# A change to a kernel

A Trainium2 kernel in raw Bass. Each change is traced through the code before it is run; then its result is given, and at the end why.

## The inputs

The reference program's inputs, by name, type and shape:

~~~text
x: float32 [3125, 128]
src: int32 [100000]
dst: int32 [100000]
edge_type_200: int32 [100000]
edge_weight1: float32 [100000, 1]
L0_gnn_V1: float32 [8, 128, 128]
L0_gnn_comp1: float32 [200, 8]
L0_gnn_loop1: float32 [128, 128]
L0_gnn_bias1: float32 [128]
L0_gnn_V2: float32 [8, 128, 128]
L0_gnn_comp2: float32 [200, 8]
L0_gnn_loop2: float32 [128, 128]
L0_gnn_bias2: float32 [128]
L1_gnn_W1: float32 [128, 128]
L1_gnn_b1: float32 [128]
L1_gnn_W2: float32 [128, 128]
L1_gnn_b2: float32 [128]
~~~

## The kernel

This version passes the check below. Parts that the changes do not touch are left out, as marked.

~~~python
from contextlib import ExitStack
import concourse.bass as bass
import numpy as np
from concourse import mybir
ALU = mybir.AluOpType
ACT = mybir.ActivationFunctionType
AX = mybir.AxisListType
F32, F16, BF16, I32 = mybir.dt.float32, mybir.dt.float16, mybir.dt.bfloat16, mybir.dt.int32
P = 128
N, D, E, R, NB = 3125, 128, 100000, 200, 8
GROUPS = -(-N // P)
LAST_ROWS = N - (GROUPS - 1) * P
TILES = 784
RAW = 7
# ... lines 15 to 20 stand in the diff
RING = 4 * CHUNK
CHUNKS = TILES // CHUNK
SRC_BLOCKS = GROUPS
AW = SRC_BLOCKS * WIN
ET = 8
ET_CHUNKS = TILES // ET
RH = R // 2
PAD_DST = 4000
EPS = 1e-5
def after(eng, sem, value):
    if isinstance(value, int) and value <= 0:
        return
    eng.wait_ge(sem, value)
def is_group(g, number):
    return isinstance(g, int) and g == number
class Chain:
    def __init__(self, eng, sem, base=0):
        self.eng, self.sem, self.at, self.count = eng, sem, base, 0
    def link(self, ins):
        self.at, self.count = self.at + 1, self.count + 1
        ins.then_inc(self.sem, 1)
        self.eng.wait_ge(self.sem, self.at)
def semaphore(nc, t, ctx, name):
    if t.second_branch and t.numbers:
        return ctx.enter_context(nc.semaphore(name, num=t.numbers.pop()))
    made = ctx.enter_context(nc.semaphore(name))
    if t.first_branch:
        t.numbers.append(made.num)
    return made
def flat(ap):
    return ap.rearrange("p a b -> p (a b)")
def one(ap, g):
    if isinstance(g, int):
        return ap[:, g, :]
    return ap[:, bass.ds(g, 1), :].rearrange("p a b -> p (a b)")
def prepare(nc, io, t):
    x, src, dst, norm = io["x"], io["src"], io["dst"], io["edge_weight1"]
    with ExitStack() as ctx:
        sb = lambda n, s, d: ctx.enter_context(nc.sbuf_tensor("pre_" + n, s, d))
        sem = lambda n: ctx.enter_context(nc.semaphore("pre_" + n))
        raw_src, raw_dst = sb("raw_src", [P, RAW, P], I32), sb("raw_dst", [P, RAW, P], I32)
# ... lines 62 to 68 stand in the diff
        before = sb("before", [P, RAW, WINDOWS], BF16)
        va, vb = sb("va", [P, RAW, WINDOWS], F32), sb("vb", [P, RAW, WINDOWS], F32)
        vc = sb("vc", [P, RAW, WINDOWS], F32)
        first = sb("first", [P, WINDOWS], F32)
        r1, r2 = sb("r1", [P, WINDOWS], F32), sb("r2", [P, WINDOWS], F32)
        bad, bad2 = sb("bad", [P, 1], F32), sb("bad2", [P, 1], F32)
        pos_f = sb("pos_f", [P, WINDOWS, 8], F32)
        ones_bf = sb("ones_bf", [P, P], BF16)
        ia, ib, dst_i = sb("ia", [P, TILES], I32), sb("ib", [P, TILES], I32), sb("dst_i", [P, TILES], I32)
        fa, fb = sb("fa", [P, TILES], F32), sb("fb", [P, TILES], F32)
        comp = sb("comp", [RH, 2, 2 * NB], F32)
        rest = sb("rest", [RH, 2, 2 * NB], F32)
        ps = lambda n: ctx.enter_context(nc.psum_tensor("pre_" + n, [P, 512], F32))
# ... lines 82 to 96 stand in the diff
            eng.dma_start(raw[0:rows, RAW - 1, :], flat_dram[full:full + rows * P].rearrange("(q e) -> q e", e=P)).then_inc(done, 16)
# ... lines 98 to 108 stand in the diff
                sp.dma_start(t.W[i][:, :], io[name]).then_inc(w_in, 16)
            for i, name in enumerate(("L0_gnn_bias1", "L0_gnn_bias2")):
# ... lines 111 to 131 stand in the diff
            g.memset(t.X[:, GROUPS - 1, :], 0.0).then_inc(pads_set, 1)
            g.memset(raw_src[:, RAW - 1, :], 0).then_inc(pads_set, 1)
            g.memset(raw_dst[:, RAW - 1, :], PAD_DST).then_inc(pads_set, 1)
            g.memset(raw_norm[:, RAW - 1, :], 0.0).then_inc(pads_set, 1)
            g.memset(t.ident[:, :], 0.0).then_inc(consts_set, 1)
            g.memset(t.ones[:, :], 1.0).then_inc(consts_set, 1)
            g.memset(ones_bf[:, :], 1.0).then_inc(consts_set, 1)
            g.memset(t.ones16[:, :], 1.0).then_inc(consts_set, 1)
            pool.wait_ge(consts_set, 4)
            g.affine_select(out=t.ident[:, :], in_=t.ident[:, :], compare_op=ALU.not_equal, fill=1.0, base=0,
                            pattern=[[-1, P]], channel_multiplier=1).then_inc(consts_set, 1)
            io_ = lambda out, pattern, base=0, cm=0: g.iota(out, pattern=pattern, base=base, channel_multiplier=cm,
                                                           allow_small_or_imprecise_dtypes=True).then_inc(consts_set, 1)
            io_(win_lo[:, :], [[WIN, WINDOWS]])
            io_(tile_id[:, :], [[P, RAW]], cm=1)
            io_(ring_lo[:, :], [[CHUNK, WINDOWS // 4], [0, 4]], base=-CHUNK)
            io_(kk[:, :], [[1, 8]])
            io_(t.neg_win[:, :], [[-WIN, WINDOWS]])
            io_(t.win512[:, :], [[512, WINDOWS]])
            io_(t.iota16[:, :], [[1, WIN]])
            io_(t.iota400[:, :], [[1, AW]])
# ... lines 153 to 171 stand in the diff
            turn(raw_norm, ps_norm, norm_t)
            pe.wait_ge(bad_ready, 1)
            m.matmul(ps_bad[:, 0:1], t.ones[:, :], bad[:, :], start=True, stop=True).then_inc(bad_done, 1)
        @block.vector
# ... lines 176 to 198 stand in the diff
            dve.wait_ge(consts_set, 16)
            wide = [P, RAW, WINDOWS]
            v.tensor_tensor(before[:, :, :], t_max[:, :].unsqueeze(2).to_broadcast(wide),
                            win_lo[:, :].unsqueeze(1).to_broadcast(wide), ALU.is_lt).then_inc(before_ready, 1)
            k.link(v.scalar_tensor_tensor(out=va[:, :, :], in0=win_lo[:, :].unsqueeze(1).to_broadcast(wide), scalar=float(WIN),
                                          in1=t_min[:, :].unsqueeze(2).to_broadcast(wide), op0=ALU.add, op1=ALU.is_gt))
            dve.wait_ge(before_ready, 1)
            k.link(v.tensor_tensor(va[:, :, :], va[:, :, :], before[:, :, :], ALU.subtract))
            dve.wait_ge(first_done, 1)
            k.link(v.tensor_scalar(first[:, :], ps_first[:, 0:WINDOWS], float(TILES - SPAN), None, ALU.min))
            k.link(v.tensor_tensor(vb[:, :, :], first[:, :].unsqueeze(1).to_broadcast(wide),
                                   tile_id[:, :].unsqueeze(2).to_broadcast(wide), ALU.subtract))
            k.link(v.tensor_scalar(vc[:, :, :], vb[:, :, :], 0.0, None, ALU.is_gt))
            k.link(v.scalar_tensor_tensor(out=vc[:, :, :], in0=vb[:, :, :], scalar=float(1 - SPAN), in1=vc[:, :, :],
                                          op0=ALU.is_lt, op1=ALU.add))
            k.link(v.tensor_tensor(va[:, :, :], va[:, :, :], vc[:, :, :], ALU.mult))
            k.link(v.tensor_reduce(bad[:, :], va[:, :, :], AX.XY, ALU.add))
            k.link(v.tensor_tensor(r1[:, :], first[:, :], ring_lo[:, :], ALU.is_lt))
            k.link(v.scalar_tensor_tensor(out=r2[:, :], in0=first[:, :], scalar=float(SPAN - 3 * CHUNK), in1=ring_lo[:, :],
                                          op0=ALU.add, op1=ALU.is_gt))
            k.link(v.tensor_tensor(r1[:, :], r1[:, :], r2[:, :], ALU.add))
            k.link(v.tensor_reduce(bad2[:, :], r1[:, :], AX.X, ALU.add))
            v.tensor_tensor(bad[:, :], bad[:, :], bad2[:, :], ALU.add).then_inc(bad_ready, 1)
            k.link(v.tensor_tensor(pos_f[:, :, :], first[:, :].unsqueeze(2).to_broadcast([P, WINDOWS, 8]),
                                   kk[:, :].unsqueeze(1).to_broadcast([P, WINDOWS, 8]), ALU.add))
# ... lines 224 to 240 stand in the diff
            k.link(v.tensor_copy(fa[:, :], ib[:, :]))
            k.link(v.tensor_single_scalar(ia[:, :], dst_i[:, :], WIN - 1, ALU.bitwise_and))
            k.link(v.tensor_copy(fb[:, :], ia[:, :]))
            k.link(v.tensor_scalar(t.key[:, :], t.dst[:, :], 32.0, None, ALU.mult))
            k.link(v.scalar_tensor_tensor(out=t.key[:, :], in0=fa[:, :], scalar=16.0, in1=t.key[:, :], op0=ALU.mult, op1=ALU.add))
            k.link(v.scalar_tensor_tensor(out=t.key[:, :], in0=fb[:, :], scalar=-31.0, in1=t.key[:, :], op0=ALU.mult, op1=ALU.add))
            dve.wait_ge(comp_in, 64)
            k.link(v.tensor_copy(t.comp[:, 0, :, :], comp[:, :, :]))
            k.link(v.tensor_tensor(rest[:, :, :], comp[:, :, :], t.comp[:, 0, :, :], ALU.subtract))
            k.link(v.tensor_copy(t.comp[:, 1, :, :], rest[:, :, :]))
            k.link(v.tensor_tensor(rest[:, :, :], rest[:, :, :], t.comp[:, 1, :, :], ALU.subtract))
            k.link(v.tensor_copy(t.comp[:, 2, :, :], rest[:, :, :]))
            dve.wait_ge(bad_done, 1)
            k.link(v.tensor_scalar(t.slow[:, :], ps_bad[0:1, 0:1], 0.0, None, ALU.is_gt))
class Coefficients:
    def __init__(self, nc, io, t, ctx, name):
        self.nc, self.io, self.t = nc, io, t
        sem = lambda n: semaphore(nc, t, ctx, f"{name}_{n}")
        self.etype = ctx.enter_context(nc.sbuf_tensor(f"{name}_types", [RH, 2, ET * P], I32))
        self.onehot = ctx.enter_context(nc.sbuf_tensor(f"{name}_onehot", [RH, 2, 2, ET * P], BF16))
        self.ps = ctx.enter_context(nc.psum_tensor(f"{name}_ps", [P, 512], F32))
        self.etype_in = [sem("types_in0"), sem("types_in1")]
        self.onehot_ready, self.product_done, self.coef_ready = sem("onehot_ready"), sem("product_done"), sem("coef_ready")
    def load(self, eng, m, s):
        after(eng, self.onehot_ready, m - 1)
        count = ET * P if not isinstance(m, int) else min(ET * P, E - m * ET * P)
        rows = self.io["edge_type_200"].rearrange("(a n) -> a n", a=1)
        eng.dma_start(self.etype[:, s, 0:count], rows[:, bass.ds(m * ET * P, count)].to_broadcast([RH, count]))\
           .then_inc(self.etype_in[s], 16)
    def make_onehot(self, eng, m, half_m, s):
        after(eng, self.product_done, m - 1)
        eng.wait_ge(self.etype_in[s], (half_m + 1) * 16)
        for h in range(2):
            ins = self.nc.vector.tensor_scalar(self.onehot[:, s, h, :], self.etype[:, s, :], self.t.type_id[0:RH, h:h + 1],
                                               None, ALU.is_equal)
        ins.then_inc(self.onehot_ready, 1)
    def multiply(self, eng, m, s):
        after(eng, self.coef_ready, m)
        eng.wait_ge(self.onehot_ready, m + 1)
        for e in range(ET):
            for h in range(2):
                for part in range(3):
                    ins = self.nc.tensor.matmul(self.ps[:, e * 2 * NB:(e + 1) * 2 * NB], self.onehot[:, s, h, e * P:(e + 1) * P],
                                                self.t.comp[:, part, h, :], start=(h == 0 and part == 0),
                                                stop=(h == 1 and part == 2))
        ins.then_inc(self.product_done, 1)
    def scale(self, eng, m):
        eng.wait_ge(self.product_done, m + 1)
        for l in range(2):
            ins = self.nc.vector.tensor_tensor(self.t.coef[l][:, bass.ds(m * ET, ET), :],
                                               self.ps[:, 0:ET * 2 * NB].rearrange("p (e l b) -> p l e b", l=2, b=NB)[:, l, :, :],
                                               self.t.norm[:, bass.ds(m * ET, ET)].unsqueeze(2).to_broadcast([P, ET, NB]), ALU.mult)
        ins.then_inc(self.coef_ready, 1)
class Finish:
    def __init__(self, nc, t, ctx, name, layer):
        self.nc, self.t, self.layer = nc, t, layer
        sb = lambda n, s, d: ctx.enter_context(nc.sbuf_tensor(f"{name}_{n}", s, d))
        sem = lambda n: semaphore(nc, t, ctx, f"{name}_{n}")
        self.sem_passed = sem("passed")
        self.ZT = sb("ZT", [P, NB, P], F32)
        self.h_stage, self.hT = sb("h_stage", [P, P], F32), sb("hT", [P, P], F32)
        self.ps_h = ctx.enter_context(nc.psum_tensor(f"{name}_ps_h", [P, 512], F32))
        self.ps_o = ctx.enter_context(nc.psum_tensor(f"{name}_ps_o", [P, 512], F32))
        self.staged, self.turned, self.hT_ready = sem("staged"), sem("turned"), sem("hT_ready")
        self.out_done, self.h_new, self.rows_out = sem("out_done"), sem("h_new"), sem("rows_out")
        if layer == 1:
            self.xs, self.hn, self.r = sb("xs", [P, P], F32), sb("hn", [P, P], F32), sb("r", [P, P], F32)
            self.hp, self.parts, self.hnT = sb("hp", [P, P], F32), sb("parts", [P, 3, P], BF16), sb("hnT", [P, P], F32)
            self.stats, self.mv, self.roots = sb("stats", [P, 6], F32), sb("mv", [P, 2], F32), sb("roots", [P, 2], F32)
            self.xs_ready, self.xs_kept, self.var_ready, self.sd_ready = sem("xs_ready"), sem("xs_kept"), sem("var_ready"), sem("sd_ready")
# ... lines 311 to 313 left out
    def hold(self, act, sem, value):
        if isinstance(value, int) and value <= 0:
            return
        act.wait_ge(sem, value)
        act.sem_inc(self.sem_passed, 1)
    def act_stage(self, act, g):
        self.hold(act, self.turned, g)
        self.nc.scalar.activation(self.h_stage[:, :], one(self.t.H, g), ACT.Copy).then_inc(self.staged, 1)
# ... lines 322 to 328 left out
    def pe_out(self, pe, g):
# ... lines 330 to 332 left out
        for b in range(NB):
# ... lines 334 to 343 left out
    def act_relu(self, act, g, rows_dram):
        self.hold(act, self.out_done, g + 1)
        self.nc.scalar.activation(one(self.t.H, g), self.ps_o[:, 0:P], ACT.Relu).then_inc(self.h_new, 1)
        self.hold(act, self.h_new, g + 1)
        act.dma_start(rows_dram[bass.ds(g * P, P), :], one(self.t.H, g)).then_inc(self.rows_out, 16)
    def act_x(self, act, g):
        self.hold(act, self.xs_ready, g + 1)
        self.nc.scalar.activation(one(self.t.X, g), self.xs[:, :], ACT.Copy).then_inc(self.xs_kept, 1)
        self.hold(act, self.var_ready, g + 1)
        self.nc.scalar.activation(self.roots[:, :], self.roots[:, :], ACT.Sqrt).then_inc(self.sd_ready, 1)
    def act_hnT(self, act, g):
        self.hold(act, self.w1_done, g)
        self.hold(act, self.hn_turned, g + 1)
        self.nc.scalar.activation(self.hnT[:, :], self.ps_h[:, P:2 * P], ACT.Copy).then_inc(self.hnT_ready, 1)
    def act_parts(self, act, g, rows_dram=None):
        t, s = self.t, self.nc.scalar
        self.hold(act, self.parts_ready, g + 1)
        s.activation(one(t.HP[0], g), self.hp[:, :], ACT.Copy).then_inc(self.parts_kept, 1)
        out = t.S[0][:, bass.ds(g, 1), :, :].rearrange("p a b c -> p (a b) c")
        s.activation(out, self.parts[:, :, :], ACT.Copy).then_inc(self.parts_kept, 1)
        if rows_dram is not None:
            self.hold(act, self.parts_kept, 2 * (g + 1))
            act.dma_start(rows_dram[bass.ds(g * P, P), :], one(t.HP[0], g)).then_inc(self.rows_out, 16)
    def dve_x(self, dve, g):
# ... lines 368 to 371 left out
        v.tensor_tensor(self.xs[:, :], self.ps_o[:, 0:P], one(t.X, g), ALU.add).then_inc(self.xs_ready, 1)
        dve.wait_ge(self.xs_ready, g + 1)
        self.k.link(v.bn_stats(self.stats[:, :], self.xs[:, :]))
        dve.sem_inc(self.sem_passed, 1)
        self.k.link(v.bn_aggr(self.mv[:, :], self.stats[:, :]))
        v.tensor_scalar(self.roots[:, 0:1], self.mv[:, 1:2], EPS, None, ALU.add)
        v.tensor_scalar(self.roots[:, 1:2], t.deg[:, bass.ds(g, 1)], 1.0, None, ALU.add).then_inc(self.var_ready, 1)
    def dve_norm(self, dve, g):
        t, v, k = self.t, self.nc.vector, self.k
        dve.wait_ge(self.sd_ready, g + 1)
        k.link(v.reciprocal(self.roots[:, :], self.roots[:, :]))
        v.tensor_scalar(t.dinv[:, bass.ds(g, 1)], self.roots[:, 1:2], 1.0, None, ALU.mult)
        k.link(v.tensor_scalar(self.r[:, :], self.xs[:, :], self.mv[:, 0:1], self.roots[:, 0:1], ALU.subtract, ALU.mult))
        v.tensor_scalar(self.hn[:, :], self.r[:, :], 0.0, None, ALU.max).then_inc(self.hn_ready, 1)
    def dve_parts(self, dve, g):
# ... lines 387 to 389 left out
        k.link(v.tensor_scalar(self.hp[:, :], self.ps_o[:, P:2 * P], self.roots[:, 1:2], None, ALU.mult))
        split(v, k, self.hp, self.r, self.parts, self.parts_ready)
        assert k.count == 8
def split(v, k, whole, r, parts, done):
    k.link(v.tensor_scalar(parts[:, 0, :], whole[:, :], 1.0, None, ALU.mult))
    k.link(v.tensor_tensor(r[:, :], whole[:, :], parts[:, 0, :], ALU.subtract))
    k.link(v.tensor_scalar(parts[:, 1, :], r[:, :], 1.0, None, ALU.mult))
    v.tensor_tensor(parts[:, 2, :], r[:, :], parts[:, 1, :], ALU.subtract).then_inc(done, 1)
def relational_layer(nc, io, t, layer, rows_in, rows_out):
    name = f"rel{layer}"
    with ExitStack() as ctx:
        sb = lambda n, s, d: ctx.enter_context(nc.sbuf_tensor(f"{name}_{n}", s, d))
        sem = lambda n: semaphore(nc, t, ctx, f"{name}_{n}")
        ps = lambda n: ctx.enter_context(nc.psum_tensor(f"{name}_{n}", [P, 512], F32))
        idx = [sb(f"idx{i}", [P, CHUNK], I32) for i in range(2)]
        match = [sb(f"match{i}", [P, SPAN, WIN], F32) for i in range(2)]
        C = [sb(f"C{i}", [P, SPAN, NB, WIN], F32) for i in range(2)]
        Z = [sb(f"Z{i}", [P, P], F32) for i in range(2)]
        fin = Finish(nc, t, ctx, name, layer)
# ... lines 409 to 415 stand in the diff
        ring = t.ring
        M = [sb(f"M{i}", [P, SPAN, AW], BF16) for i in range(2)]
        lo = [sb(f"lo{i}", [P, SPAN, P], BF16) for i in range(2)]
        A = sb("A", [P, SRC_BLOCKS, P], F16)
        ps_a = [ps("ps_a0"), ps("ps_a1")]
        m_ready, a_done, a_kept = sem("m_ready"), sem("a_done"), sem("a_kept")
        deg_done, deg_kept, a_out = sem("deg_done"), sem("deg_kept"), sem("a_out")
        co = Coefficients(nc, io, t, ctx, name) if layer == 0 else None
        block = ctx.enter_context(nc.Block())
        AHEAD = 12
        def hold(eng, s, value):
            if isinstance(value, int) and value <= 0:
                return
            eng.wait_ge(s, value)
            eng.sem_inc(passed, 1)
        def groups(eng, body):
# ... lines 432 to 446 left out
            return (g + 1, pair + 1 if is_group(g, GROUPS - 3) else pair) if parity == 0 else None
        def slabs_before(pair, parity):
            more = layer == 1 and isinstance(pair, int) and pair >= (GROUPS - 3) // 2
            return pair + (parity + 1 if more else parity)
        def windows(g):
            return LAST_WINDOWS if is_group(g, GROUPS - 1) else WPG
        def chunks_next(pair, parity):
            if layer or parity == 0:
                return 0
            if isinstance(pair, int):
                return min(8, max(0, ET_CHUNKS - AHEAD - 8 * pair))
            return 8
        @block.gpsimd
# ... lines 460 to 476 stand in the diff
            chunk(CHUNKS - 1, (CHUNKS - 1) // 2, 0)
        if layer == 0:
            @block.sync
            def _(sp):
                for m in range(AHEAD):
                    co.load(sp, m, m % 2)
                def group(pair, parity):
                    for i in range(chunks_next(pair, parity)):
                        co.load(sp, pair * 8 + (AHEAD + i), i % 2)
                groups(sp, group)
        @block.vector
        def _(dve):
            v = nc.vector
            if layer == 0:
                for m in range(AHEAD):
                    co.make_onehot(dve, m, m // 2, m % 2)
                    if m:
                        co.scale(dve, m - 1)
                co.scale(dve, AHEAD - 1)
            regs = [dve.alloc_register(f"{name}_first{i}") for i in range(WPG)]
            more_regs = [dve.alloc_register(f"{name}_slab_first{i}") for i in range(WPG)] if layer == 1 else None
            def build_factors(j, bj, i, start):
                s = i % 2
                after(dve, a_done, bj - 1)
                for k in range(SPAN):
                    tile = bass.ds(start + k, 1)
                    v.tensor_scalar(M[s][:, k, :], t.iota400[:, :], t.win512[:, bass.ds(j, 1)], t.key[:, tile],
                                    ALU.add, ALU.is_equal)
                    ins = v.tensor_scalar(lo[s][:, k, :], t.iota128[:, :], t.src_lo[:, tile], None, ALU.is_equal)
                ins.then_inc(m_ready, 1)
            def match_nodes(j, i, start):
                s = i % 2
                tiles = bass.ds(start, SPAN)
                shape = [P, SPAN, WIN]
                v.scalar_tensor_tensor(out=match[s][:, :, :], in0=t.dst[:, tiles].unsqueeze(2).to_broadcast(shape),
                                       scalar=t.neg_win[:, bass.ds(j, 1)],
                                       in1=t.iota16[:, :].unsqueeze(1).to_broadcast(shape),
                                       op0=ALU.add, op1=ALU.is_equal).then_inc(match_ready, 1)
            def weigh(j, i, start):
                s, tiles = i % 2, bass.ds(start, SPAN)
                after(dve, z_done, j - 1)
                dve.wait_ge(match_ready, j + 1)
                shape = [P, SPAN, NB, WIN]
                v.tensor_tensor(C[s][:, :, :, :], match[s][:, :, :].unsqueeze(2).to_broadcast(shape),
                                t.coef[layer][:, tiles, :].unsqueeze(3).to_broadcast(shape), ALU.mult).then_inc(c_ready, 1)
            def keep_deg(g, order):
                dve.wait_ge(deg_done, order + 1)
                v.tensor_scalar(t.deg[:, bass.ds(g, 1)], fin.ps_h[:, 2 * P:2 * P + 1], 1.0, None, ALU.mult).then_inc(deg_kept, 1)
# ... lines 525 to 536 left out
            def group(pair, parity):
                g = pair * 2 + parity
                dve.load(regs, t.first[0:1, bass.ds(g * WPG, WPG)])
                starts = [dve.snap(r, min_val=0, max_val=TILES - SPAN) for r in regs]
                built, built_starts = slab(pair, parity), starts
                if layer == 1 and built:
                    dve.load(more_regs, t.first[0:1, bass.ds(built[0] * WPG, WPG)])
                    built_starts = [dve.snap(r, min_val=0, max_val=TILES - SPAN) for r in more_regs]
                chunks = chunks_next(pair, parity)
                if layer == 0:
                    made = AHEAD + pair * 8
                    dve.wait_ge(co.coef_ready, min(made, ET_CHUNKS) if isinstance(made, int) else made)
# ... lines 549 to 568 left out
        def _(pe):
# ... lines 570 to 579 left out
            def group(pair, parity):
# ... lines 581 to 584 left out
                for i in range(WPG):
                    if i < windows(g):
# ... lines 587 to 589 left out
                        if i == 0:
                            pe.wait_ge(ring_even, (g + 1) * (16 * CHUNK))
                            pe.wait_ge(ring_odd, (g if is_last else g + 1) * (16 * CHUNK))
                        if i == WPG // 2 and not is_last:
                            pe.wait_ge(ring_even, (g + 2) * (16 * CHUNK))
                        after(pe, z_ready, j - 1)
                        pe.wait_ge(c_ready, j + 1)
                        for k in range(SPAN):
                            ins = m_.matmul(ps_z[s][:, 0:P], C[s][:, k, :, :].rearrange("p b w -> p (b w)"), one(ring, at[k]),
                                            start=(k == 0), stop=(k == SPAN - 1))
                        ins.then_inc(z_done, 1)
                    if built:
# ... lines 602 to 604 left out
                        for k in range(SPAN):
                            ins = m_.matmul(ps_a[s][:, 0:AW], lo[s][:, k, :], M[s][:, k, :], start=(k == 0), stop=(k == SPAN - 1))
                        ins.then_inc(a_done, 1)
# ... lines 608 to 621 left out
                if built:
                    pe.wait_ge(a_kept, (built[1] + 1) * WPG)
                    for b in range(SRC_BLOCKS):
                        ins = m_.matmul(fin.ps_h[:, 2 * P:2 * P + 1], A[:, b, :], t.ones16[:, 0:1],
                                        start=(b == 0), stop=(b == SRC_BLOCKS - 1))
                    ins.then_inc(deg_done, 1)
# ... lines 628 to 632 left out
        def _(act):
            s_ = nc.scalar
            def keep_zt(g, i):
# ... lines 636 to 639 left out
                s_.activation(fin.ZT[:, :, i * WIN:(i + 1) * WIN],
                              ps_t[:, 0:P].rearrange("p (b w) -> p b w", b=NB), ACT.Copy).then_inc(zt_ready, 1)
# ... lines 642 to 685 left out
def dense_layer(nc, t, layer, out):
    name = f"gcn{layer}"
    last = layer == 1
    with ExitStack() as ctx:
        sb = lambda n, s, d: ctx.enter_context(nc.sbuf_tensor(f"{name}_{n}", s, d))
        sem = lambda n: semaphore(nc, t, ctx, f"{name}_{n}")
        ps = lambda n: ctx.enter_context(nc.psum_tensor(f"{name}_{n}", [P, 512], F32))
        A = [sb(f"A{s}", [P, SRC_BLOCKS, P], F16) for s in range(SLOTS)]
# ... lines 694 to 711 left out
        def _(sp):
            def load(g, s, m):
                after(sp, agg_done, g - (SLOTS - 1))
                sp.dma_start(A[s][:, :, :].rearrange("p b n -> p (b n)"),
                             t.A_dram[bass.ds(g, 1), :, :].rearrange("a p n -> (a p) n")).then_inc(a_in[s], 16)
            slots(sp, load)
        @block.tensor
        def _(pe):
            def group(g, s, m):
                pe.wait_ge(a_in[s], (m + 1) * 16)
                after(pe, tail.z_ready, g - (SLOTS - 1))
                for b in range(SRC_BLOCKS):
                    ins = nc.tensor.matmul(ps_g[s][:, 0:3 * P], A[s][:, b, :], t.S[layer][:, b, :, :].rearrange("p c n -> p (c n)"),
                                           start=(b == 0), stop=(b == SRC_BLOCKS - 1))
                ins.then_inc(agg_done, 1)
# ... lines 727 to 761 left out
class DenseTail:
    def __init__(self, nc, t, ctx, name, last):
        self.nc, self.t, self.last = nc, t, last
        sem = lambda n: semaphore(nc, t, ctx, f"{name}_{n}")
        self.z_ready, self.passed = sem("z_ready"), sem("waits_passed")
        self.layer = 1 if last else 0
        if not last:
            sb = lambda n, s, d: ctx.enter_context(nc.sbuf_tensor(f"{name}_{n}", s, d))
            ps = lambda n: ctx.enter_context(nc.psum_tensor(f"{name}_{n}", [P, 512], F32))
# ... lines 771 to 775 left out
    def combine(self, dve, v, k, g, z):
        t = self.t
        k.link(v.tensor_tensor(z[:, :], z[:, :], one(t.HP[self.layer], g), ALU.add))
        ins = v.scalar_tensor_tensor(out=z[:, :], in0=z[:, :], scalar=t.dinv[:, bass.ds(g, 1)],
                                     in1=t.bias_all[self.layer][:, :], op0=ALU.mult, op1=ALU.add)
        if self.last:
            k.link(ins)
            v.tensor_tensor(z[:, :], z[:, :], one(t.X, g), ALU.add).then_inc(self.z_ready, 1)
        else:
            ins.then_inc(self.z_ready, 1)
# ... lines 786 to 791 left out
    def hold(self, act, sem, value):
        if isinstance(value, int) and value <= 0:
            return
        act.wait_ge(sem, value)
        act.sem_inc(self.passed, 1)
    def store(self, act, g, z, out, done):
        rows = LAST_ROWS if isinstance(g, int) and g == GROUPS - 1 else P
        self.hold(act, self.z_ready, g + 1)
        act.dma_start(out[bass.ds(g * P, rows), :], z[0:rows, :]).then_inc(done, 16)
    def act(self, act, g):
        hold = lambda sem, value: self.hold(act, sem, value)
# ... lines 803 to 805 left out
        s.activation(self.zT[:, :], self.ps_t[:, 0:P], ACT.Relu).then_inc(self.zT_ready, 1)
# ... lines 807 to 849 left out
class AnyOrder:
    def __init__(self, nc, t, ctx, name, rows_in):
        self.nc, self.t, self.rows_in, self.name = nc, t, rows_in, name
        sb = lambda n, s, d: ctx.enter_context(nc.sbuf_tensor(f"{name}_{n}", s, d))
        sem = lambda n: semaphore(nc, t, ctx, f"{name}_{n}")
        self.idx, self.rows = sb("idx", [P, 1], I32), sb("rows", [P, D], F32)
        self.match = sb("match", [P, P], F32)
        self.idx_ready, self.landed, self.done, self.passed = sem("idx_ready"), sem("landed"), sem("done"), sem("pool_waits_passed")
        self.match_ready, self.factor_ready, self.sum_ready = sem("match_ready"), sem("factor_ready"), sem("sum_ready")
        self.cleared, self.dve_passed = sem("cleared"), sem("dve_waits_passed")
    def gather(self, pool):
        with pool.Fori(0, GROUPS) as g:
            with pool.Fori(0, TILES) as tile:
# ... lines 863 to 865 left out
                self.nc.gpsimd.tensor_copy(self.idx[:, :], self.t.idx[:, bass.ds(tile, 1)]).then_inc(self.idx_ready, 1)
                pool.wait_ge(self.idx_ready, n + 1)
                pool.sem_inc(self.passed, 1)
                self.nc.gpsimd.indirect_dma_start(self.rows[:, :], None, self.rows_in,
                                                  bass.IndirectOffsetOnAxis(ap=self.idx[:, 0:1], axis=0)).then_inc(self.landed, 16)
            pool.wait_ge(self.done, (g + 1) * TILES + 1)
            pool.sem_inc(self.passed, 1)
            pool.inc_swdge_sem([self.landed], [TILES * 16], mode="sub")
    def wait_rows(self, pe, tile, n):
        pe.wait_ge(self.idx_ready, n + 1)
        pe.wait_ge(self.landed, (tile + 1) * 16)
    def one_hot(self, dve, g, tile, n):
        dve.wait_ge(self.done, n + 1)
        self.nc.vector.tensor_scalar(self.match[:, :], self.t.iota128[:, :], self.t.group_lo[:, bass.ds(g, 1)],
                                     self.t.dst[:, bass.ds(tile, 1)], ALU.add, ALU.is_equal).then_inc(self.match_ready, 1)
        dve.wait_ge(self.match_ready, n + 1)
def any_order_relational(nc, t, layer, rows_in, rows_out):
    name = f"any_rel{layer}"
    with ExitStack() as ctx:
        ps = lambda n: ctx.enter_context(nc.psum_tensor(f"{name}_{n}", [P, 512], F32))
        C = ctx.enter_context(nc.sbuf_tensor(f"{name}_C", [P, NB, P], F32))
# ... lines 887 to 891 left out
        HB = NB // 2
# ... lines 893 to 896 left out
        def _(pe):
            m_ = nc.tensor
            pe.sem_inc(way.done, 1)
            with pe.Fori(0, GROUPS) as g:
                pe.wait_ge(fin.staged, g + 1)
                m_.transpose(fin.ps_h[:, 0:P], fin.h_stage[:, :], t.ident[:, :]).then_inc(fin.turned, 1)
                with pe.Fori(0, TILES) as tile:
# ... lines 904 to 908 left out
                    for h in range(2):
                        ins = m_.matmul(ps_z[h][:, :], way.rows[:, :], C[:, h * HB:(h + 1) * HB, :].rearrange("p b n -> p (b n)"),
                                        start=True, stop=True)
                    ins.then_inc(way.done, 1)
                pe.wait_ge(way.sum_ready, (g + 1) * TILES)
# ... lines 914 to 918 left out
        def _(act):
            with act.Fori(0, GROUPS) as g:
                nc.scalar.activation(fin.h_stage[:, :], one(t.H, g), ACT.Copy).then_inc(fin.staged, 1)
# ... lines 922 to 931 left out
        def _(dve):
# ... lines 933 to 936 left out
            with dve.Fori(0, GROUPS) as g:
# ... lines 938 to 940 left out
                with dve.Fori(0, TILES) as tile:
# ... lines 942 to 944 left out
                    v.tensor_tensor(C[:, :, :], way.match[:, :].unsqueeze(1).to_broadcast(shape),
                                    t.coef[layer][:, bass.ds(tile, 1), :].rearrange("p a b -> p (a b)").unsqueeze(2).to_broadcast(shape),
                                    ALU.mult).then_inc(way.factor_ready, 1)
# ... lines 948 to 951 left out
                    for h in range(2):
                        z = flat(fin.ZT[:, h * HB:(h + 1) * HB, :])
                        ins = v.tensor_tensor(z, z, ps_z[h][:, :], ALU.add)
                    ins.then_inc(way.sum_ready, 1)
# ... lines 956 to 961 left out
def any_order_gcn(nc, t, layer, rows_in, rows_out, out):
    name = f"any_gcn{layer}"
    last = layer == 1
    with ExitStack() as ctx:
        z = ctx.enter_context(nc.sbuf_tensor(f"{name}_z", [P, P], F32))
        ps_g = ctx.enter_context(nc.psum_tensor(f"{name}_ps_g", [P, 512], F32))
        tail = DenseTail(nc, t, ctx, name, last)
        way = AnyOrder(nc, t, ctx, name, rows_in)
        chain, stored = semaphore(nc, t, ctx, f"{name}_chain"), semaphore(nc, t, ctx, f"{name}_stored")
        block = ctx.enter_context(nc.Block())
        def groups(eng, body):
# ... lines 973 to 979 left out
        def _(pe):
            pe.sem_inc(way.done, 1)
            def group(g):
                with pe.Fori(0, TILES) as tile:
                    n = tile + g * TILES
# ... lines 985 to 992 left out
            groups(pe, group)
        @block.scalar
        def _(act):
            def group(g):
                if last:
                    tail.store(act, g, z, out, stored)
                else:
                    tail.hold(act, tail.turned, g + 1)
                    nc.scalar.activation(tail.zT[:, :], tail.ps_t[:, 0:P], ACT.Relu).then_inc(tail.zT_ready, 1)
                    tail.hold(act, tail.parts_ready, g + 1)
                    nc.scalar.activation(one(t.HP[1], g), tail.hp[:, :], ACT.Copy).then_inc(tail.parts_kept, 1)
                    tail.hold(act, tail.parts_kept, g + 1)
                    act.dma_start(rows_out[bass.ds(g * P, P), :], one(t.HP[1], g)).then_inc(stored, 16)
            groups(act, group)
            act.wait_ge(stored, 16 * GROUPS)
        @block.vector
        def _(dve):
            v = nc.vector
            def group(g):
# ... lines 1012 to 1014 left out
                with dve.Fori(0, TILES) as tile:
                    n = tile + g * TILES
                    way.one_hot(dve, g, tile, n)
                    dve.wait_ge(way.done, n + 2)
                    v.tensor_tensor(z[:, :], z[:, :], ps_g[:, 0:P], ALU.add).then_inc(way.sum_ready, 1)
# ... lines 1020 to 1023 left out
                else:
                    dve.wait_ge(tail.w_done, g + 1)
                    v.tensor_scalar(tail.hp[:, :], tail.ps_o[:, 0:P], t.dinv[:, bass.ds(g, 1)], None, ALU.mult)\
                     .then_inc(tail.parts_ready, 1)
                    dve.wait_ge(tail.parts_kept, g + 1)
            groups(dve, group)
class Tensors:
    pass
def program(nc, io, out, force_slow=False):
    t = Tensors()
    t.numbers, t.first_branch, t.second_branch = [], False, False
    with ExitStack() as ctx:
        sb = lambda n, s, d: ctx.enter_context(nc.sbuf_tensor(n, s, d))
        dram = lambda n, s, d: nc.dram_tensor(n, s, d, kind="Internal").ap()
        t.h1_dram, t.h2_dram = dram("h1_rows", (GROUPS * P, D), F32), dram("h2_rows", (GROUPS * P, D), F32)
        t.A_dram = dram("A_slabs", (GROUPS, P, SRC_BLOCKS * P), F16)
        t.X, t.H = sb("X", [P, GROUPS, D], F32), sb("H", [P, GROUPS, D], F32)
        t.V = [sb(f"V{i}", [P, NB, D], F32) for i in range(2)]
        t.W = [sb(f"W{i}", [P, D], F32) for i in range(4)]
        t.bias_row = [sb(f"bias_row{i}", [1, D], F32) for i in range(2)]
        t.bias_all = [sb(f"bias_all{i}", [P, D], F32) for i in range(2)]
        t.ident, t.ones, t.ones16 = sb("ident", [P, P], F32), sb("ones", [P, P], F32), sb("ones16", [P, 2], F16)
        t.idx = sb("idx_table", [P, TILES], I32)
        t.dst, t.norm = sb("dst_table", [P, TILES], F32), sb("norm_table", [P, TILES], F32)
        t.src_lo, t.key = sb("src_lo_table", [P, TILES], F32), sb("key_table", [P, TILES], F32)
        t.comp = sb("comp_parts", [RH, 3, 2, 2 * NB], BF16)
        t.neg_win, t.win512 = sb("neg_win", [P, WINDOWS], F32), sb("win512", [P, WINDOWS], F32)
        t.group_lo = sb("group_lo", [P, GROUPS], F32)
        t.iota16, t.iota400, t.iota128 = sb("iota16", [P, WIN], F32), sb("iota400", [P, AW], F16), sb("iota128", [P, P], F16)
# ... lines 1053 to 1058 stand in the diff
        right = lambda c, n, s, d: c.enter_context(nc.sbuf_tensor(n, s, d, side="right"))
        left = lambda c, n, s, d: c.enter_context(nc.sbuf_tensor(n, s, d))
        t.HP, t.S = [None, None], [None, None]
        t.first_branch = True
        with nc.If(slow == 0):
# ... lines 1064 to 1070 stand in the diff
                    relational_layer(nc, io, t, 1, t.h2_dram, None)
                t.HP[1] = right(parts, "hp1", [P, GROUPS, D], F32)
                t.S[1] = right(parts, "hp1_parts", [P, GROUPS, 3, D], BF16)
                dense_layer(nc, t, 0, out)
                dense_layer(nc, t, 1, out)
        t.first_branch, t.second_branch = False, True
        with nc.Else():
            with ExitStack() as parts:
                t.coef = [left(parts, f"any_coef{i}", [P, TILES, NB], F32) for i in range(2)]
                t.HP = [left(parts, f"any_hp{i}", [P, GROUPS, D], F32) for i in range(2)]
                t.S = [left(parts, "any_parts", [P, GROUPS, 3, D], BF16), None]
                any_order_coefficients(nc, io, t)
                any_order_relational(nc, t, 0, t.h1_dram, t.h2_dram)
# ... lines 1084 to 1086 left out
_INS = ["x", "src", "dst", "edge_type_200", "edge_weight1", "L0_gnn_V1", "L0_gnn_comp1", "L0_gnn_loop1", "L0_gnn_bias1",
        "L0_gnn_V2", "L0_gnn_comp2", "L0_gnn_loop2", "L0_gnn_bias2", "L1_gnn_W1", "L1_gnn_b1", "L1_gnn_W2", "L1_gnn_b2"]
def kernel(**inputs):
# ... lines 1090 to 1094 left out
    arrays, io = {}, {}
    for name in _INS:
        a = _np.ascontiguousarray(inputs[name])
        arrays[f"in_{name}_dram"] = a
        io[name] = nc.dram_tensor(f"in_{name}_dram", a.shape, _mybir.dt.from_np(a.dtype), kind="ExternalInput").ap()
    out = nc.dram_tensor("out_0_dram", (N, D), _mybir.dt.float32, kind="ExternalOutput").ap()
    program(nc, io, out)
    r = _run(nc, [arrays], core_ids=[0])
    return r.results[0]["out_0_dram"]
~~~

## The check

Each version is built for the chip and then run in the instruction-level simulator with its race detector on. The run must end, and the outputs must be finite and agree with the reference within bounds. A version can fail by a data race, a semaphore race, a deadlock, NaN or inf, wrong values, a read of memory that it has not written, or a refusal by the build. The simulator fills memory that was never written with NaN and refuses most reads of bytes that still belong to an earlier tile.

## Change 1, to the kernel above

~~~diff
--- before.py
+++ after.py
@@ -15,6 +15,8 @@
 WIN = 16
 WPG = P // WIN
 WINDOWS = GROUPS * WPG
+XG = 5
+FIRST_TILES = 24
 LAST_WINDOWS = -(-LAST_ROWS // WIN)
 SPAN = 6
 CHUNK = 16
@@ -62,7 +64,7 @@
         raw_norm = sb("raw_norm", [P, RAW, P], F32)
         src_f, dst_f = sb("src_f", [P, RAW, P], F32), sb("dst_f", [P, RAW, P], F32)
         stats, mv = sb("stats", [P, GROUPS, 6], F32), sb("mv", [P, GROUPS, 2], F32)
-        rstd = sb("rstd", [P, GROUPS], F32)
+        rstd, shift = sb("rstd", [P, GROUPS], F32), sb("shift", [P, GROUPS], F32)
         t_max, t_min, tile_id = sb("t_max", [P, RAW], F32), sb("t_min", [P, RAW], F32), sb("tile_id", [P, RAW], F32)
         win_lo, ring_lo = sb("win_lo", [P, WINDOWS], F32), sb("ring_lo", [P, WINDOWS], F32)
         kk = sb("kk", [P, 8], F32)
@@ -82,15 +84,17 @@
         ps_src, ps_dst, ps_norm = [ps("s0"), ps("s1")], [ps("d0"), ps("d1")], [ps("n0"), ps("n1")]
         ps_first, ps_bad = ps("ps_first"), ps("ps_bad")
         pads_set, consts_set = sem("pads_set"), sem("consts_set")
-        x_in, src_in, dst_in, norm_in = sem("x_in"), sem("src_in"), sem("dst_in"), sem("norm_in")
+        x_in = [sem(f"x_in{c}") for c in range(GROUPS // XG)]
+        src_in, dst_in, norm_in = sem("src_in"), sem("dst_in"), sem("norm_in")
         w_in, comp_in = sem("w_in"), sem("comp_in")
-        ve, ve_ln = sem("vector_chain"), sem("centred")
+        ve, scale_ready = sem("vector_chain"), sem("scale_ready")
         var_ready, sd_ready, h_ready, h_out = sem("var_ready"), sem("sd_ready"), sem("h_ready"), sem("h_out")
         srcf_ready, dstf_ready, src_t, dst_t, norm_t = (sem(n) for n in ("srcf", "dstf", "src_t", "dst_t", "norm_t"))
         before_ready, first_done, bad_ready, bad_done = (sem(n) for n in ("before", "first_done", "bad_ready", "bad_done"))
         full = (RAW - 1) * P * P
         rows = (E - full) // P
         tail = E - full - rows * P
+        idx_table_ready = sem("idx_table_ready")
         block = ctx.enter_context(nc.Block())
         def edge_loads(eng, raw, flat_dram, done):
             eng.dma_start(raw[:, 0:RAW - 1, :], flat_dram[0:full].rearrange("(c q e) -> q c e", q=P, e=P)).then_inc(done, 16)
@@ -98,11 +102,20 @@
             eng.dma_start(raw[rows:rows + 1, RAW - 1, 0:tail], flat_dram[full + rows * P:E].rearrange("(q e) -> q e", q=1)).then_inc(done, 16)
         @block.sync
         def _(sp):
-            sp.dma_start(t.X[:, 0:GROUPS - 1, :], x[0:(GROUPS - 1) * P, :].rearrange("(g p) d -> p g d", p=P)).then_inc(x_in, 16)
+            for c in range(GROUPS // XG):
+                g0, g1 = c * XG, min(c * XG + XG, GROUPS - 1)
+                sp.dma_start(t.X[:, g0:g1, :], x[g0 * P:g1 * P, :].rearrange("(g p) d -> p g d", p=P)).then_inc(x_in[c], 16)
             sp.wait_ge(pads_set, 4)
-            sp.dma_start(t.X[0:LAST_ROWS, GROUPS - 1, :], x[(GROUPS - 1) * P:N, :]).then_inc(x_in, 16)
+            sp.dma_start(t.X[0:LAST_ROWS, GROUPS - 1, :], x[(GROUPS - 1) * P:N, :]).then_inc(x_in[-1], 16)
             edge_loads(sp, raw_dst, dst, dst_in)
+            h_rows = t.h1_dram.rearrange("(g p) d -> p g d", p=P)
+            for c in range(GROUPS // XG):
+                sp.wait_ge(h_ready, c + 1)
+                sp.dma_start(h_rows[:, c * XG:(c + 1) * XG, :], t.H[:, c * XG:(c + 1) * XG, :]).then_inc(h_out, 16)
             edge_loads(sp, raw_norm, norm.rearrange("e a -> (e a)"), norm_in)
+            for l, name in enumerate(("L0_gnn_comp1", "L0_gnn_comp2")):
+                for h in range(2):
+                    sp.dma_start(comp[:, h, l * NB:(l + 1) * NB], io[name][h * RH:(h + 1) * RH, :]).then_inc(comp_in, 16)
             for i, name in enumerate(("L0_gnn_V1", "L0_gnn_V2")):
                 sp.dma_start(t.V[i][:, :, :], io[name].rearrange("b d o -> d b o")).then_inc(w_in, 16)
             for i, name in enumerate(("L0_gnn_loop1", "L0_gnn_loop2", "L1_gnn_W1", "L1_gnn_W2")):
@@ -111,21 +124,25 @@
                 sp.dma_start(t.bias_row[i][:, :], io[name].rearrange("(a n) -> a n", a=1)).then_inc(w_in, 16)
             for i, name in enumerate(("L1_gnn_b1", "L1_gnn_b2")):
                 sp.dma_start(t.bias_all[i][:, :], io[name].rearrange("(a n) -> a n", a=1).to_broadcast([P, D])).then_inc(w_in, 16)
-            sp.wait_ge(h_ready, 1)
-            sp.dma_start(t.h1_dram.rearrange("(g p) d -> p g d", p=P), t.H[:, :, :]).then_inc(h_out, 16)
             sp.wait_ge(w_in, 10 * 16)
-            sp.wait_ge(h_out, 16)
+            sp.wait_ge(h_out, GROUPS // XG * 16)
         @block.scalar
         def _(act):
-            for l, name in enumerate(("L0_gnn_comp1", "L0_gnn_comp2")):
-                for h in range(2):
-                    act.dma_start(comp[:, h, l * NB:(l + 1) * NB], io[name][h * RH:(h + 1) * RH, :]).then_inc(comp_in, 16)
             act.wait_ge(pads_set, 4)
             edge_loads(act, raw_src, src, src_in)
-            act.wait_ge(var_ready, 1)
-            nc.scalar.activation(rstd[:, :], rstd[:, :], ACT.Sqrt).then_inc(sd_ready, 1)
-            act.wait_ge(ve_ln, 1)
-            nc.scalar.activation(t.H[:, :, :], t.H[:, :, :], ACT.Relu).then_inc(h_ready, 1)
+            def relu(c):
+                act.wait_ge(scale_ready, c + 1)
+                for g in range(c * XG, (c + 1) * XG):
+                    ins = nc.scalar.activation(t.H[:, g, :], t.X[:, g, :], ACT.Relu, bias=shift[:, g:g + 1],
+                                               scale=rstd[:, g:g + 1])
+                ins.then_inc(h_ready, 1)
+            for c in range(GROUPS // XG):
+                act.wait_ge(var_ready, c + 1)
+                cols = rstd[:, c * XG:(c + 1) * XG]
+                nc.scalar.activation(cols, cols, ACT.Sqrt).then_inc(sd_ready, 1)
+                if c:
+                    relu(c - 1)
+            relu(GROUPS // XG - 1)
         @block.gpsimd
         def _(pool):
             g = nc.gpsimd
@@ -153,19 +170,26 @@
             io_(t.iota128[:, :], [[1, P]])
             io_(t.type_id[:, :], [[RH, 2]], cm=1)
             io_(t.group_lo[:, :], [[P, GROUPS]])
+            pool.wait_ge(src_in, 48)
+            g.tensor_copy(src_f[:, :, :], raw_src[:, :, :]).then_inc(srcf_ready, 1)
+            pool.wait_ge(h_out, GROUPS // XG * 16)
+            pool.wait_ge(idx_table_ready, 1)
+            for i in range(FIRST_TILES):
+                g.indirect_dma_start(t.ring[:, i, :], None, t.h1_dram,
+                                     bass.IndirectOffsetOnAxis(ap=t.idx[:, i:i + 1], axis=0)).then_inc(t.first_in[i // CHUNK % 2], 16)
         @block.tensor
         def _(pe):
             m = nc.tensor
-            pe.wait_ge(before_ready, 1)
-            for c in range(RAW):
-                ins = m.matmul(ps_first[:, 0:WINDOWS], ones_bf[:, :], before[:, c, :], start=(c == 0), stop=(c == RAW - 1))
-            ins.then_inc(first_done, 1)
             def turn(blocks, ps_pair, done):
                 for c in range(RAW):
                     ins = m.transpose(ps_pair[c // 4][:, c % 4 * P:(c % 4 + 1) * P], blocks[:, c, :], t.ident[:, :])
                 ins.then_inc(done, 1)
             pe.wait_ge(srcf_ready, 1)
             turn(src_f, ps_src, src_t)
+            pe.wait_ge(before_ready, 1)
+            for c in range(RAW):
+                ins = m.matmul(ps_first[:, 0:WINDOWS], ones_bf[:, :], before[:, c, :], start=(c == 0), stop=(c == RAW - 1))
+            ins.then_inc(first_done, 1)
             pe.wait_ge(dstf_ready, 1)
             turn(dst_f, ps_dst, dst_t)
             pe.wait_ge(norm_in, 48)
@@ -176,23 +200,33 @@
         def _(dve):
             v = nc.vector
             k = Chain(dve, ve)
-            dve.wait_ge(x_in, 32)
-            for g in range(GROUPS):
-                ins = v.bn_stats(stats[:, g, :], t.X[:, g, :])
-            k.link(ins)
-            for g in range(GROUPS):
-                ins = v.bn_aggr(mv[:, g, :], stats[:, g, :])
-            k.link(ins)
-            v.tensor_scalar(rstd[:, :], mv[:, :, 1], EPS, None, ALU.add).then_inc(var_ready, 1)
+            def finish_scale(c):
+                cols = slice(c * XG, (c + 1) * XG)
+                dve.wait_ge(sd_ready, c + 1)
+                k.link(v.reciprocal(rstd[:, cols], rstd[:, cols]))
+                v.scalar_tensor_tensor(out=shift[:, cols], in0=mv[:, cols, 0], scalar=-1.0, in1=rstd[:, cols],
+                                       op0=ALU.mult, op1=ALU.mult).then_inc(scale_ready, 1)
+            for c in range(GROUPS // XG):
+                groups = range(c * XG, (c + 1) * XG)
+                dve.wait_ge(x_in[c], 32 if c == GROUPS // XG - 1 else 16)
+                for g in groups:
+                    ins = v.bn_stats(stats[:, g, :], t.X[:, g, :])
+                k.link(ins)
+                for g in groups:
+                    ins = v.bn_aggr(mv[:, g, :], stats[:, g, :])
+                k.link(ins)
+                v.tensor_scalar(rstd[:, c * XG:(c + 1) * XG], mv[:, c * XG:(c + 1) * XG, 1], EPS, None, ALU.add).then_inc(var_ready, 1)
+                if c:
+                    finish_scale(c - 1)
+            finish_scale(GROUPS // XG - 1)
+            cut = 4 * P
+            def column(out, pair):
+                v.tensor_copy(out[:, 0:cut], pair[0][:, :])
+                return v.tensor_copy(out[:, cut:TILES], pair[1][:, 0:TILES - cut])
+            dve.wait_ge(src_t, 1)
+            column(t.idx, ps_src).then_inc(idx_table_ready, 1)
             dve.wait_ge(dst_in, 48)
             v.tensor_copy(dst_f[:, :, :], raw_dst[:, :, :]).then_inc(dstf_ready, 1)
-            dve.wait_ge(sd_ready, 1)
-            k.link(v.reciprocal(rstd[:, :], rstd[:, :]))
-            for g in range(GROUPS):
-                ins = v.tensor_scalar(t.H[:, g, :], t.X[:, g, :], mv[:, g, 0:1], rstd[:, g:g + 1], ALU.subtract, ALU.mult)
-            ins.then_inc(ve_ln, 1)
-            dve.wait_ge(src_in, 48)
-            v.tensor_copy(src_f[:, :, :], raw_src[:, :, :]).then_inc(srcf_ready, 1)
             dve.wait_ge(dstf_ready, 1)
             v.tensor_reduce(t_max[:, :], dst_f[:, :, :], AX.X, ALU.max)
             k.link(v.tensor_reduce(t_min[:, :], dst_f[:, :, :], AX.X, ALU.min))
@@ -224,17 +258,12 @@
             k.link(v.tensor_copy(t.pos[:, :, :], pos_f[0:1, :, :]))
             k.link(v.tensor_single_scalar(t.pos[:, :, :], t.pos[:, :, :], RING - 1, ALU.bitwise_and))
             k.link(v.tensor_copy(t.first[:, :], first[0:1, :]))
-            cut = 4 * P
-            def column(out, pair):
-                v.tensor_copy(out[:, 0:cut], pair[0][:, :])
-                k.link(v.tensor_copy(out[:, cut:TILES], pair[1][:, 0:TILES - cut]))
-            dve.wait_ge(src_t, 1)
-            column(t.idx, ps_src)
             dve.wait_ge(dst_t, 1)
             column(t.dst, ps_dst)
-            column(dst_i, ps_dst)
+            k.link(column(dst_i, ps_dst))
             dve.wait_ge(norm_t, 1)
-            column(t.norm, ps_norm)
+            k.link(column(t.norm, ps_norm))
+            dve.wait_ge(idx_table_ready, 1)
             k.link(v.tensor_single_scalar(ia[:, :], t.idx[:, :], P - 1, ALU.bitwise_and))
             k.link(v.tensor_copy(t.src_lo[:, :], ia[:, :]))
             k.link(v.tensor_single_scalar(ib[:, :], t.idx[:, :], 7, ALU.logical_shift_right))
@@ -409,7 +438,7 @@
         ps_z = [ps("ps_z0"), ps("ps_z1")]
         ps_t = ps("ps_t")
         idx_ready = sem("idx_ready")
-        ring_even, ring_odd = sem("ring_even"), sem("ring_odd")
+        ring_even, ring_odd = t.first_in if layer == 0 else (sem("ring_even"), sem("ring_odd"))
         z_done, t_done = sem("z_done"), sem("t_done")
         match_ready, c_ready, z_ready, zt_ready = sem("match_ready"), sem("c_ready"), sem("z_ready"), sem("zt_ready")
         passed = sem("waits_passed")
@@ -460,17 +489,17 @@
         def _(pool):
             g_ = nc.gpsimd
             def chunk(c, half_c, s):
-                if not isinstance(c, int) or c >= 4:
-                    hold(pool, z_done, (c - 2) * 4)
+                hold(pool, z_done, (c - 2) * 4)
                 landed = (ring_even, ring_odd)[s % 2]
                 hold(pool, landed, CHUNK * 16 * half_c)
                 g_.tensor_copy(idx[s % 2][:, :], t.idx[:, bass.ds(c * CHUNK, CHUNK)]).then_inc(idx_ready, 1)
-                hold(pool, idx_ready, c + 1)
+                hold(pool, idx_ready, c - 3)
                 for i in range(CHUNK):
                     g_.indirect_dma_start(ring[:, s * CHUNK + i, :], None, rows_in,
                                           bass.IndirectOffsetOnAxis(ap=idx[s % 2][:, i:i + 1], axis=0)).then_inc(landed, 16)
-            for s in range(4):
-                chunk(s, s // 2, s)
+            for i in range(FIRST_TILES if layer == 0 else 0, RING):
+                g_.indirect_dma_start(ring[:, i, :], None, rows_in, bass.IndirectOffsetOnAxis(ap=t.idx[:, i:i + 1], axis=0))\
+                  .then_inc((ring_even, ring_odd)[i // CHUNK % 2], 16)
             with pool.Fori(1, CHUNKS // 4) as m:
                 for s in range(4):
                     chunk(m * 4 + s, m * 2 + s // 2, s)
@@ -1053,6 +1082,8 @@
         t.type_id = sb("type_id", [P, 2], F32)
         t.pos, t.first, t.slow = sb("pos", [1, WINDOWS, 8], I32), sb("first", [1, WINDOWS], I32), sb("slow", [1, 1], I32)
         t.deg, t.dinv = sb("deg", [P, GROUPS], F32), sb("dinv", [P, GROUPS], F32)
+        t.ring = sb("ring", [P, RING, D], F32)
+        t.first_in = [ctx.enter_context(nc.semaphore(n)) for n in ("ring_even", "ring_odd")]
         prepare(nc, io, t)
         slow = nc.values_load(t.slow[0:1, 0:1], min_val=0, max_val=1)
         hp_rows = [dram(f"hp_rows{i}", (GROUPS * P, D), F32) for i in range(2)]
@@ -1064,7 +1095,6 @@
             with ExitStack() as parts:
                 with ExitStack() as edges:
                     t.coef = [left(edges, f"coef{i}", [P, TILES, NB], F32) for i in range(2)]
-                    t.ring = left(edges, "ring", [P, RING, D], F32)
                     relational_layer(nc, io, t, 0, t.h1_dram, t.h2_dram)
                     t.HP[0] = t.H
                     t.S[0] = right(parts, "hp0_parts", [P, GROUPS, 3, D], BF16)
~~~

### Trace

1. Hunks in order.
- Constants `XG = 5`, `FIRST_TILES = 24`.
- New `shift` tile [P, 25].
- `x_in` becomes five semaphores; `ve_ln` becomes `scale_ready`; `idx_table_ready` is new.
- Sync: x loads in five parts, h1 stores in five parts, comp loads moved here, final wait on `h_out` 80.
- Scalar: Sqrt and Relu per chunk, the Relu with pointer bias and scale.
- Pool: copies `src_f`, then issues 24 gathers into `t.ring` on `t.first_in`.
- Tensor: src transposes move ahead of the `before` matmuls.
- Vector: chunked norm, early `t.idx`, links moved out of `column`.
- Relational: layer 0 takes `ring_even, ring_odd` from `t.first_in`; the first 64 gathers become a plain loop; the `idx_ready` count shifts.
- `t.ring` and `first_in` become global.

2. x loads. `GROUPS // XG` is 5. c=0 loads groups 0..4, c=2 groups 10..14, c=4 groups 20..23 because of `min(25, 24)`; the last-rows DMA also increments `x_in[-1]`. The vector wait is 16 for c=0..3 and 32 for c=4. Each wait asks for every increment its semaphore receives, so no partial count is used. The memset of group 24 precedes through `pads_set` 4.

3. Norm chain. c=0: bn_stats linked, bn_aggr linked, rstd columns 0..4, `var_ready` 1. Scalar waits 1, takes Sqrt in place, `sd_ready` 1. At c=1 the vector engine writes columns 5..9 and then runs `finish_scale(0)`: wait `sd_ready` 1, linked reciprocal, `shift`, `scale_ready` 1. `relu(0)` waits `scale_ready` 1 and reads X, shift and rstd. At the last, `finish_scale(4)` waits 5 and `relu(4)` waits 5. Relu(x·rstd − mean·rstd) is the old value. `shift` is written before it is read, under that name, and [P, 1] pointer operands are legal on ScalarE.

4. h1 stores. Sync waits `h_ready` c+1 and stores five groups, `h_out` +16 each. Both readers, sync and pool, wait for 80, the total. Could the order on sync lock? `h_ready` needs only x; the dst loads are already issued; the norm loads come later, and nothing before `h_ready` needs them. No cycle.

5. Source path. Pool waits `src_in` 48 and copies to `src_f`; PE waits `srcf_ready` and transposes with `t.ident`. Formerly `before_ready` stood in front and carried `consts_set` 16. Is `t.ident` finished? The affine_select precedes the copy on pool. Per the Trainium skill's GPSIMD page each core starts an instruction after its own share of the previous one, and completion needs all eight cores, so the copy's completion covers the ident write. The zero padding of `raw_src` is ordered through `pads_set`, the act DMA and `src_in`. Closed.

6. `t.idx`. The vector engine waits `src_t`, copies 512 columns from bank s0 and 272 from s1 (384 were written), then increments `idx_table_ready` on the second copy. Pool waits it before the gathers; the later reader of `t.idx` on vector also waits it. `column(t.dst, ...)` is unlinked, but its reader `t.key` follows several linked instructions on the strict FIFO vector queue. PE's later `before` matmuls need only vector work that does not wait for them. No lock there.

7. Space. `t.ring` is 64·512 = 32768 bytes per partition, now also live in `prepare`, in the dense layers and in the Else branch. The Else branch adds 50176 + 25600 + 19200 of named tables, clear of 208 KiB with the printed globals. Relational layers held the ring already.

8. `idx_ready`. The first dynamic chunk is now c=4: one increment, `c - 3` = 1. c=20: 17 increments, wait 17. c=48: 45 increments, wait 45. Counts agree. The z_done hold is 8 at c=4, and positive for all dynamic chunks.

9. Gathers on the ring semaphores. Before, `chunk` ran for s=0..3 with `hold(pool, landed, CHUNK * 16 * half_c)`: chunk 2 had half_c 1, so it waited `ring_even` 256 before issuing tiles 32..47, and chunk 3 waited `ring_odd` 256. The new loop is `for i in range(FIRST_TILES if layer == 0 else 0, RING)` with no hold. In layer 1, tiles 0..15 and 32..47 all increment `ring_even`, 32 DMAs and 512 counts, issued without a wait between them. In layer 0, tiles 0..15 come from `prepare`, tiles 32..47 from the loop, again 512 counts on `t.first_in[0]`; the odd one gets tiles 16..31 and 48..63.

10. Who waits for an intermediate value? PE at g=0, i=0: `pe.wait_ge(ring_even, (g + 1) * (16 * CHUNK))` is 256, and `ring_odd` 256. Only half of 512 outstanding. Can tiles 32..47 supply part of the 256 while one of tiles 0..15 is still in flight? The Trainium skill's DMA page says each of 16 engines posts its own +1, nothing orders DMAs across engines, and two DMAs sharing one semaphore can pass an intermediate wait early. So yes: engine 0 may be ahead while engine 7 still writes tile 3.

11. Does another wait close it? In layer 0, pool does not wait for `first_in` in the printed end of `prepare`; its last instructions are the gathers, and sync waits only `h_out` and `w_in`. A block-end drain of these DMAs is not printed, and it could not cover layer 1, whose 64 gathers are all in one loop. PE's next line at i=4 waits 512, after four windows were read. Later chunks keep the hold: c=4 waits 512, c=6 waits 768, so only the first ring fill is exposed.

12. Weighing. Steps 2 to 8 close. Steps 9 to 11 leave a 256 wait that increments from two unordered sets of gathers can meet, in layer 1 surely and in layer 0 as printed. The early ring read is the consequence, a data race behind the semaphore race. A check that follows semaphore increments is expected to report the semaphore race first, on the ring semaphores.

Verdict before the run: it fails with a semaphore race (chance of passing: 13 in 100).

### Result

The version failed with a semaphore race.

~~~text
SemaphoreRace: PE (I-5193) waits for semaphore $101 ring_odd >= 256, which can be met by Pool (I-491) (incremented it to 144), Pool (I-494) (incremented it to 160), Pool (I-497) (incremented it to 176), Pool (I-500) (incremented it to 192), Pool (I-503) (incremented it to 208), Pool (I-506) (incremented it to 224), Pool (I-509) (incremented it to 240), Pool (I-512) (incremented it to 256) and also by Pool (I-587) (incremented it to 400), Pool (I-590) (incremented it to 416), Pool (I-593) (incremented it to 432), Pool (I-596) (incremented it to 448), Pool (I-599) (incremented it to 464), Pool (I-602) (incremented it to 480), Pool (I-605) (incremented it to 496), Pool (I-608) (incremented it to 512): on hardware the wait may pass after either.
~~~

## Trying a fix

Steps 9 and 10 found it: PE's wait for `ring_odd` >= 256 can be met by tiles 24..31 (I-491 to I-512) or by tiles 48..63 (up to I-608, 512). The unrolled loop must regain both holds, `ring_even` before tile 32 and `ring_odd` before tile 48.

~~~diff
--- before.py
+++ after.py
@@ -499,4 +499,6 @@
                                           bass.IndirectOffsetOnAxis(ap=idx[s % 2][:, i:i + 1], axis=0)).then_inc(landed, 16)
             for i in range(FIRST_TILES if layer == 0 else 0, RING):
+                if i >= 2 * CHUNK and i % CHUNK == 0:
+                    hold(pool, (ring_even, ring_odd)[i // CHUNK % 2], CHUNK * 16)
                 g_.indirect_dma_start(ring[:, i, :], None, rows_in, bass.IndirectOffsetOnAxis(ap=t.idx[:, i:i + 1], axis=0))\
                   .then_inc((ring_even, ring_odd)[i // CHUNK % 2], 16)
~~~

Before tile 32 only 256 increments of `ring_even` exist, and before tile 48 only 256 of `ring_odd`, in both layers. Later increments are then ordered after those that PE counts, and the dynamic chunks keep their holds at 512 and above. Neither hold needs PE, so no cycle arises. The remaining risk is a hidden fault, for instance PE's reading of `t.ident` behind `srcf_ready` alone, though those transposes ran before the reported wait. Chance of passing: 85 in 100.

The patched version passed the check.

The run shows that the added holds together remove the fault in the message; by the code it is layer 0's hold before tile 48 that orders the message's later set after its first. No hold was tested alone, and the patched version was not run on a chip. The try's "tiles 48..63" is too wide: the message's later set begins at 400, which is tile 56, and so lists tiles 56..63. The patch cures the fault. It gives up the issue of tiles 32..63 without a wait and keeps the early gathers.

## Why change 1 failed

For a wait for at least a count, an increment that it did not count is safe when ordered after the wait or after the increments that it counted. Before the change, `hold(pool, landed, CHUNK * 16 * half_c)` gave the second order for chunks 2 and 3.

The message reports a case with neither order, and the Trainium skill's DMA page gives the ground: the 16 engines finish independently. A chip could therefore read ring slots before their rows land; that harm was not run.

The trace in hindsight. Steps 9 and 10 decided it: the missing hold and the 256 wait with 512 counts outstanding. The message settles the doubt of step 11 for layer 0: its `ring_odd` wait races, and both sets that the message lists are issued by the loop, after `prepare`, so no drain at the end of `prepare` could have ordered them. Whether such a drain covers layer 0's `ring_even` wait the message does not say.

Step 7's space claim rested on a partial sum. The patched version passed with two holds added, so no fault that these holds do not cure was hidden behind the first in this check.

To carry over. When a prologue stops calling a helper, list the waits inside it, and check whether any consumer waits for an intermediate count that a second unordered set of DMAs on the same semaphore could supply.
